# Sharing the edge-weight spread between ScalarE and VectorE, and reworking the expert phase: unrolled row gathers and adds, chunked weight loads, moved weight splits

A Trainium2 kernel in raw Bass, reviewed for correctness before it was run.

## The reference

~~~python
import numpy as np
import jax
import jax.numpy as jnp
def _softmax(x, axis=-1):
    return jax.nn.softmax(x, axis=axis)
def _gelu(x):
    return jax.nn.gelu(x, approximate=True)
def _silu(x):
    return jax.nn.silu(x)
def _sigmoid(x):
    return jax.nn.sigmoid(x)
def _layernorm(x, axis=-1, eps=1e-05):
    m = jnp.mean(x, axis=axis, keepdims=True)
    v = jnp.var(x, axis=axis, keepdims=True)
    return (x - m) / jnp.sqrt(v + eps)
def _scatter_add(tgt, idx, src, axis=0):
    return tgt.at[idx].add(src)
def _segment_sum(src, seg, n):
    return jax.ops.segment_sum(src, seg, n)
kernel_name = 'mk_gnn_ffn_d1_gnn_r32_c3d6ba'
def setup_inputs(seed: int=0):
    np.random.seed(seed)
    _w = jnp.asarray
    def _rec_inputs():
        import jax
        import jax.numpy as jnp
        _gk = jax.random.key(seed)
        x = -0.0006008 + 1.001 * jax.random.normal(jax.random.fold_in(_gk, 1), (3125, 256), jnp.float32)
        _s = jax.random.randint(jax.random.fold_in(_gk, 2), (25000,), 0, 3125, jnp.int32)
        _d = jax.random.randint(jax.random.fold_in(_gk, 3), (25000,), 0, 3125, jnp.int32)
        _loop = jnp.arange(3125, dtype=jnp.int32)
        src = jnp.concatenate([_s, _d, _loop])
        dst = jnp.concatenate([_d, _s, _loop])
        _o = jnp.argsort(dst, stable=True)
        src = src[_o]
        dst = dst[_o]
        edge_attr_64 = 5.96457e-05 + 0.999887 * jax.random.normal(jax.random.fold_in(_gk, 12), (53125, 64), jnp.float32)
        node_vec1 = jax.random.uniform(jax.random.fold_in(_gk, 13), (3125, 1), jnp.float32, 0.0, 0.999943)
        return (x, src, dst, edge_attr_64, node_vec1)
    x, src, dst, edge_attr_64, node_vec1 = _rec_inputs()
    def _L0_gnn_setup():
        import jax, jax.numpy as jnp
        import numpy as np
        N_NODES = 10000
        N_EDGES = 5000
        IN_FEATS = 256
        E_DIMS = 64
        NEG_SLOPE = 0.01
        key = jax.random.key(seed)
        ks = jax.random.split(key, 8)
        h = jax.random.normal(ks[0], (N_NODES, IN_FEATS), dtype=jnp.float32)
        w = jax.random.normal(ks[1], (N_EDGES, E_DIMS), dtype=jnp.float32)
        snorm_n = jax.random.uniform(ks[2], (N_NODES, 1), dtype=jnp.float32)
        edge_src = jax.random.randint(ks[3], (N_EDGES,), 0, N_NODES, dtype=jnp.int64)
        edge_dst = jax.random.randint(ks[4], (N_EDGES,), 0, N_NODES, dtype=jnp.int64)
        W_self = jax.random.normal(ks[5], (IN_FEATS, IN_FEATS), dtype=jnp.float32) * np.sqrt(2.0 / IN_FEATS)
        W_func = jax.random.normal(ks[6], (IN_FEATS, IN_FEATS), dtype=jnp.float32) * np.sqrt(2.0 / IN_FEATS)
        W_att = jax.random.normal(ks[7], (1, 2 * IN_FEATS + E_DIMS), dtype=jnp.float32) * np.sqrt(2.0 / (2 * IN_FEATS + E_DIMS))
        return {'h': h, 'w': w, 'snorm_n': snorm_n, 'edge_src': edge_src, 'edge_dst': edge_dst, 'W_self': W_self, 'W_func': W_func, 'W_att': W_att}
    _L0_gnn_all = _L0_gnn_setup()
    _L0_gnn_in = {k: v for k, v in _L0_gnn_all.items() if k in ('W_self', 'W_func', 'W_att')}
    del _L0_gnn_all
    def _L0_ffn_setup():
        import jax, jax.numpy as jnp
        import numpy as np
        N_EXPERTS = 8
        TOP_K = 2
        key = jax.random.key(seed)
        ks = jax.random.split(key, 5)
        B, T, C, E, H = (8, 64, 256, 8, 682)
        scale = 1.0 / np.sqrt(C)
        return {'x': jax.random.normal(ks[0], (B, T, C), dtype=jnp.float32), 'router_w': jax.random.normal(ks[1], (E, C), dtype=jnp.float32) * scale, 'w1': jax.random.normal(ks[2], (E, H, C), dtype=jnp.float32) * scale, 'w2': jax.random.normal(ks[3], (E, C, H), dtype=jnp.float32) * (1.0 / np.sqrt(H)), 'w3': jax.random.normal(ks[4], (E, H, C), dtype=jnp.float32) * scale}
    _L0_ffn_all = _L0_ffn_setup()
    _L0_ffn_in = {k: v for k, v in _L0_ffn_all.items() if k in ('router_w', 'w1', 'w2', 'w3')}
    del _L0_ffn_all
    return {'x': x, 'src': src, 'dst': dst, 'edge_attr_64': edge_attr_64, 'node_vec1': node_vec1, 'L0_gnn_W_self': _L0_gnn_in['W_self'], 'L0_gnn_W_func': _L0_gnn_in['W_func'], 'L0_gnn_W_att': _L0_gnn_in['W_att'], 'L0_ffn_router_w': _L0_ffn_in['router_w'], 'L0_ffn_w1': _L0_ffn_in['w1'], 'L0_ffn_w2': _L0_ffn_in['w2'], 'L0_ffn_w3': _L0_ffn_in['w3']}
def reference(x, src, dst, edge_attr_64, node_vec1, L0_gnn_W_self, L0_gnn_W_func, L0_gnn_W_att, L0_ffn_router_w, L0_ffn_w1, L0_ffn_w2, L0_ffn_w3):
    import jax
    import jax.numpy as jnp
    def _L0_gnn_ref(h, w, snorm_n, edge_src, edge_dst, W_self, W_func, W_att):
        import jax, jax.numpy as jnp
        import numpy as np
        N_NODES = 10000
        N_EDGES = 5000
        IN_FEATS = 256
        E_DIMS = 64
        NEG_SLOPE = 0.01
        N = h.shape[0]
        h_s = h @ W_self.T
        z = h @ W_func.T
        concat_z = jnp.concatenate([z[edge_src], z[edge_dst], w], axis=-1)
        e = jax.nn.leaky_relu(concat_z @ W_att.T, negative_slope=NEG_SLOPE)[:, 0]
        m = jax.ops.segment_max(e, edge_dst, num_segments=N)
        e_exp = jnp.exp(e - m[edge_dst])
        denom = jax.ops.segment_sum(e_exp, edge_dst, num_segments=N)
        alpha = e_exp / denom[edge_dst]
        agg = jax.ops.segment_sum(alpha[:, None] * z[edge_src], edge_dst, num_segments=N)
        h_new = h_s + agg
        deg = jax.ops.segment_sum(jnp.ones_like(e), edge_dst, num_segments=N)
        h_new = jnp.where(deg[:, None] > 0, h_new, h)
        h_new = jax.nn.relu(h_new)
        return h + h_new
    def _L0_ffn_ref(x, router_w, w1, w2, w3):
        import jax, jax.numpy as jnp
        import numpy as np
        N_EXPERTS = 8
        TOP_K = 2
        B, T, C = x.shape
        flat = x.reshape(-1, C)
        logits = flat @ router_w.T
        probs = jax.nn.softmax(logits, axis=-1)
        topk_probs, topk_idx = jax.lax.top_k(probs, TOP_K)
        topk_probs = topk_probs / (jnp.sum(topk_probs, axis=-1, keepdims=True) + 1e-09)
        onehot = jax.nn.one_hot(topk_idx, N_EXPERTS, dtype=flat.dtype)
        gates = jnp.einsum('nk,nke->ne', topk_probs, onehot)
        h1 = jnp.einsum('nc,ehc->neh', flat, w1)
        h3 = jnp.einsum('nc,ehc->neh', flat, w3)
        h = jax.nn.silu(h1) * h3
        y = jnp.einsum('neh,ech->nec', h, w2)
        out = jnp.einsum('ne,nec->nc', gates, y)
        return out.reshape(B, T, C)
    x = x + _L0_gnn_ref(_layernorm(x, axis=-1), edge_attr_64, node_vec1, src, dst, L0_gnn_W_self, L0_gnn_W_func, L0_gnn_W_att)
    x = x + _L0_ffn_ref(_layernorm(x, axis=-1)[None], L0_ffn_router_w, L0_ffn_w1, L0_ffn_w2, L0_ffn_w3)[0]
    return x
_drawn_inputs = setup_inputs
def setup_inputs(seed=0):
    import zlib
    import numpy as np
    out = dict(_drawn_inputs(seed))
    spreads = {}
    factors = {}
    for name, (base, spread) in spreads.items():
        noise = np.random.default_rng([zlib.crc32(name.encode()), seed]).standard_normal(out[name].shape)
        drawn = base * np.exp(spread * noise) if base else spread * noise
        out[name] = jnp.asarray(drawn.astype(out[name].dtype))
    for name, factor in factors.items():
        out[name] = (out[name] * factor).astype(out[name].dtype)
    return out
~~~

## The kernel before

This version passed the check below.

Parts that the change does not touch are left out, as marked.

~~~python
from contextlib import ExitStack
import concourse.bass as bass
from concourse import mybir
P = 128
N, C, EDGES, EF = 3125, 256, 53125, 64
E, H = 8, 682
TILES = -(-N // P)
NP = TILES * P
G = 512
KG = G // P
LOADS = 8
GROUPS = -(-EDGES // (LOADS * G)) * LOADS
RING = 4
PAIRS = GROUPS * TILES
PAD_DST = TILES * P
AHEAD = 12
BATCH = 4
BC = BATCH * KG
WIN = 40
PAIR = 2 * G
SETTLED = 12
BEHIND = SETTLED // BATCH + 2
W_RING = 5
W_GROUPS = 4
W_LOADS = GROUPS // W_GROUPS
PARTS = ((0, 16), (16, 40), (40, 72), (72, GROUPS))
PART_AT = (0, 0, 9, 20)
COPY_AT = (0, 7, 18, 29)
PART_LOADS = [(a // W_GROUPS, b // W_GROUPS) for a, b in PARTS]
VECTORS_AT = {**{n + 2: n for n in range(10, 23)}, 30: 23, 31: 24, 32: 25}
X_LOADS = ((0, 1), (1, 2), (3, 4), (7, 6), (13, 6), (19, 6))
BLOCKS = [(a, min(G, NP - a)) for a in range(0, NP, G)]
ZR = C + 2
TR = C + E
X_SLOTS = TILES * C // (KG * ZR)
KC = C // P
HC = [(a, min(P, H - a)) for a in range(0, H, P)]
NH = len(HC)
HA = 3 * P
HB = H - HA
REST = HC[-1][1]
HALF_P = P // 2
HPAD = NH * P
W1_AT, W3_AT, W2_AT = 0, KC * H, 2 * KC * H
WE = W2_AT + NH * C
RAW = 3
PIECES = ((0, 2 * WE // 3), (2 * WE // 3, WE))
SLOTS = (2 * N + E * (P - 1)) // P
DUMP = NP
OUT_ROWS = NP + P
NODE_RING = AHEAD // BATCH
SUM_LAG = 4
IX_RING = 2 * RING
SLOPE = 0.01
QE = GROUPS * G // P
EXPERTS_AFTER = (44,)
PEEL = 3
SP_PEEL = 4
S2 = 2 * TILES
RE = TILES * E
LATE = max(S2 * SLOTS + H + 2 * HPAD + NH * P + 2 * C, KC * NP)
EPS = 1e-5
MASKED = -1e30
NO_MAX = -1e26
assert GROUPS <= P and PAIRS % LOADS == 0 and AHEAD % BATCH == 0 and GROUPS % BATCH == 0
assert SLOTS % RING == 0 and GROUPS % 2 == 0 and SETTLED % BATCH == 0
def build(nc, x, src, src_batch, dst, dst_by_edge, dst_ends, mark_rows, wt, w_func, w_func_t, w_self_t, att_nodes, att_edge,
          router, experts, out):
    fp32, i32, bf16, fp32r = mybir.dt.float32, mybir.dt.int32, mybir.dt.bfloat16, mybir.dt.float32r
    ALU, ACT, AX = mybir.AluOpType, mybir.ActivationFunctionType, mybir.AxisListType
    ztab = nc.dram_tensor("ztab", [NP, ZR], fp32, kind="Internal").ap()
    marks_tab = nc.dram_tensor("marks_tab", [2, QE + 2, P], fp32, kind="Internal").ap()
    ttab = nc.dram_tensor("ttab", [NP, TR], fp32, kind="Internal").ap()
    with ExitStack() as ctx:
        def sb(name, shape, dt=fp32):
            return ctx.enter_context(nc.sbuf_tensor(name, shape, dt))
        def sem(name):
            return ctx.enter_context(nc.semaphore(name))
        with nc.sbuf_tensor("early", [P, 5, WE], fp32) as early:
# ... lines 80 to 82 left out
        W = sb("W", [P, RAW, WE])
# ... lines 84 to 105 left out
        logits = sb("logits", [P, TILES * E])
        first_of = sb("first_of", [1, 2, GROUPS], i32)
        flag = sb("flag", [1, 1], i32)
        split_next = sb("split_next", [1, SLOTS], i32)
        expert_of = sb("expert_of", [1, SLOTS], i32)
        slot_rows = sb("slot_rows", [P, SLOTS * 2], i32)
        row_ix = sb("row_ix", [P, IX_RING, 2], i32)
        xg = sb("xg", [P, RING, TR])
        tick = sb("tick", [P, 1])
        def carve(region, at, shape, dt=fp32):
            n = 1
            for d in shape:
                n *= d
# ... lines 119 to 187 left out
        wf_nat, o = carve(W[:, 2, :], 0, [KC, C])
        Wf = W[:, :, :].rearrange("p e w -> p (e w)")
        vec_in, o = carve(Wf, 0, [W_RING, W_GROUPS // 2 * G])
        prob_hot, o = carve(Wf, max(o, WE), [3, KG * P])
        here_first, o = carve(Wf, o, [GROUPS])
        here_next, o = carve(Wf, o, [GROUPS])
        dst_neg, o = carve(Wf, o, [QE])
        run_max, o = carve(Wf, o, [4 * P])
        marks_c, o = carve(Wf, o, [4 * P])
        assert o <= 2 * WE
        run_marks = [marks_ab[:, 0, :], marks_ab[:, 1, :], marks_c]
        xg_words = xg[:, :, :].rearrange("p a b -> p (a b)")
        att_pad, o = carve(xg_words, 0, [2 * GROUPS])
# ... lines 201 to 272 left out
        ps = [ctx.enter_context(nc.psum_tensor(f"bank{b}", [P, 512], fp32)) for b in range(8)]
# ... lines 274 to 344 left out
        slots_ready = sem("slots_ready")
        experts_in = [sem(f"experts_in{k}") for k in range(RAW)]
        raw_in = sem("raw_in")
        hi_split = sem("hi_split")
        lo_split = [sem(f"lo_split{p}") for p in range(2)]
        finish_over = sem("finish_over")
        ix_ready = sem("ix_ready")
        row_gathered = [sem(f"row_gathered{k}") for k in range(RING)]
        xT_psum = sem("xT_psum")
        xT_ready = sem("xT_ready")
        xT_lo_ready = sem("xT_lo_ready")
        up_a_psum = sem("up_a_psum")
        up_b_psum = sem("up_b_psum")
# ... lines 358 to 369 left out
        with ExitStack() as way:
            def way_sem(name):
                return way.enter_context(nc.semaphore(name))
# ... lines 373 to 384 left out
            top_ready = way_sem("top_ready")
            below_ready = way_sem("below_ready")
            prob_ready = way_sem("prob_ready")
            neg_ready = way_sem("neg_ready")
            dist_ready = way_sem("dist_ready")
            hot_prob = way_sem("hot_prob")
            sums_psum = way_sem("sums_psum")
            sums_added = way_sem("sums_added")
            next_added = way_sem("next_added")
            run_marks_in = [way_sem(f"run_marks_in{k}") for k in range(AHEAD // BATCH)]
        with ExitStack() as way:
            def way_sem(name):
                return way.enter_context(nc.semaphore(name))
# ... lines 398 to 417 left out
        block = ctx.enter_context(nc.Block())
        def run(eng, total, ring, peel, stages):
            def turn(r, k):
                for lag, stage in stages:
# ... lines 422 to 436 left out
        def at_least(t, n):
            return not isinstance(t, int) or t >= n
        def held(eng):
            eng.sem_inc(passed[str(eng.engine)], 1)
        def cols(t, n, width=None):
            return bass.ds(t * n, n if width is None else width)
        def group(n):
# ... lines 444 to 450 left out
        def old_max(s):
            return scal[:, bass.ds(s // GROUPS * 3 + 2, 1)]
        def raw(e, piece):
            a, b = PIECES[piece]
            return Wf[:, bass.ds((e % RAW) * WE + a, b - a)]
        def split(e, part, piece):
            a, b = PIECES[piece]
            return split_w[:, bass.ds((e % 2) * (2 * WE) + (part * WE + a), b - a)]
        def split_hi(eng, e):
            for piece in range(2):
                nc.scalar.activation(split(e, 0, piece), raw(e, piece), ACT.Copy).then_inc(hi_split, 1)
        def split_lo(eng, v, e, piece):
            eng.wait_ge(hi_split, 2 * e + (1 + piece))
            if not isinstance(e, int):
                eng.wait_ge(lo_split[piece], e)
                held(eng)
            v.tensor_tensor(split(e, 1, piece), raw(e, piece), split(e, 0, piece).bitcast(fp32), ALU.subtract)\
                .then_inc(lo_split[piece], 1)
        def at_new_expert(eng, t, work):
            if isinstance(t, int) and t == 0:
                return
            e = eng.value_load(split_next[0:1, bass.ds(t, 1)], min_val=0, max_val=E - 1)
            with eng.If(e > 0):
                eng.wait_ge(y_psum, t)
                work(e)
        def once(eng, value):
            return value if isinstance(value, int) else eng.snap(value)
        def branch(eng, in_order, general):
            eng.wait_ge(way_ready, 1)
            bad_at = eng.value_load(flag[0:1, 0:1], min_val=0, max_val=1)
            with eng.If(bad_at == 0):
                in_order()
            with eng.Else():
                general()
        def batch(k, r):
            return r * (AHEAD // BATCH) + k // BATCH
        def pair_no(k, r):
# ... lines 488 to 495 left out
        def uses(k):
            return (TILES - k + NODE_RING - 1) // NODE_RING
        def window(eng, t):
            return eng.value_load(first_of[0:1, 0, bass.ds(t, 1)], min_val=0, max_val=NP - WIN)
        def tile_at(eng, t):
            return eng.value_load(first_of[0:1, 1, bass.ds(t, 1)], min_val=0, max_val=(TILES - 1) * ZR)
        @block.sync
        def _(sp):
# ... lines 504 to 507 left out
            for n, (t, m) in enumerate(X_LOADS):
# ... lines 509 to 511 left out
                if n == 2:
                    sp.dma_start(dst_int, dst_by_edge).then_inc(dst_in_now, 16)
                    sp.dma_start(first_of[:, :, :], dst_ends).then_inc(dst_in_now, 16)
                    sp.dma_start(first_i, dst_ends[:, 0, :].to_broadcast([P, GROUPS])).then_inc(dst_in_now, 16)
# ... lines 516 to 562 left out
            def in_order():
# ... lines 564 to 579 left out
                def marks_load(t, k, r):
# ... lines 581 to 586 left out
                    for i, (of, lo) in enumerate(((0, 0), (0, 1), (1, 2), (1, 1))):
                        sp.dma_start(run_marks[slot][0:BC, i * P:(i + 1) * P],
                                     marks_tab[of, bass.ds(b * BC + lo, BC), :]).then_inc(run_marks_in[slot], 16)
                run(sp, GROUPS, AHEAD, SP_PEEL, [(0, src_load), (0, vectors_later), (0, marks_load),
                                                 (SETTLED + 13, tiled(node_load))])
# ... lines 592 to 594 left out
            def general():
                later_vectors(W_LOADS)
                sp.wait_ge(edge_score_ready, len(PARTS))
                def load(n, k, r):
                    g = group(n)
# ... lines 600 to 616 left out
            for e in range(RAW):
                sp.wait_ge(experts_in[e], 16)
                sp.sem_inc(raw_in, 1)
            sp.wait_ge(logit_ready, TILES)
# ... lines 621 to 623 left out
            sp.wait_ge(gates_ready, 1)
            sp.dma_start(ttab[:, C:TR].rearrange("(t p) e -> p t e", p=P), gates).then_inc(gates_stored, 16)
            sp.wait_ge(gates_stored, 16)
            for e in range(RAW, E):
                for piece in range(2):
                    sp.wait_ge(lo_split[piece], e + 1 - RAW)
                sp.dma_start(W[:, e % RAW, :], experts[e, :, :]).then_inc(experts_in[e % RAW], 16)
                sp.wait_ge(experts_in[e % RAW], 16 * (e // RAW + 1))
                sp.sem_inc(raw_in, 1)
            sp.wait_ge(dump_stored, 16)
            sp.wait_ge(y_added, 16 * SLOTS)
        @block.gpsimd
        def _(pool):
            nc.gpsimd.memset(att_pad, 0.0).then_inc(att_padded, 1)
            nc.gpsimd.memset(mirror[:, :], 0.0).then_inc(blank, 1)
            nc.gpsimd.memset(ident[:, :], 0.0).then_inc(blank, 1)
            nc.gpsimd.memset(before[:, :], 1.0).then_inc(blank, 1)
            nc.gpsimd.memset(ones[:, :], 1.0).then_inc(pool_consts, 1)
            pool.wait_ge(blank, 3)
            nc.gpsimd.affine_select(out=ident[:, :], in_=ident[:, :], compare_op=ALU.not_equal, fill=1.0,
# ... lines 644 to 646 left out
            nc.gpsimd.affine_select(out=mirror[:, :], in_=mirror[:, :], compare_op=ALU.not_equal, fill=1.0,
                                    base=1 - P, pattern=[[1, P]], channel_multiplier=1).then_inc(pool_consts, 1)
            nc.gpsimd.iota(io_i, pattern=[[1, P]], base=0, channel_multiplier=0).then_inc(pool_consts, 1)
            nc.gpsimd.iota(io_n, pattern=[[P, TILES]], base=0, channel_multiplier=1).then_inc(pool_consts, 1)
            nc.gpsimd.iota(io_t, pattern=[[P, TILES]], base=P, channel_multiplier=0).then_inc(pool_consts, 1)
            nc.gpsimd.memset(zero_rows[:, :], 0.0).then_inc(pool_consts, 1)
            nc.gpsimd.memset(rows[:, :, C + 1:ZR], 1.0).then_inc(ones_set, 1)
            pool.wait_ge(z_stored, 16 * len(BLOCKS))
            def in_order():
                def gather(t, k, r):
# ... lines 657 to 660 left out
                    if at_least(t, AHEAD):
                        pool.wait_ge(sums_psum, t - AHEAD + 1)
                    held(pool)
                    for c in range(KG):
# ... lines 665 to 670 left out
            def general():
                pool.wait_ge(edge_score_ready, len(PARTS))
                def gather(n, k, r):
                    if at_least(n, LOADS):
# ... lines 675 to 687 left out
            branch(pool, in_order, general)
            pool.wait_ge(x2_ready, TILES)
            nc.gpsimd.iota(io_slot, pattern=[[1, SLOTS]], base=0, channel_multiplier=0).then_inc(late_ramps, 1)
            nc.gpsimd.iota(io_p, pattern=[[0, 1]], base=1, channel_multiplier=1).then_inc(late_ramps, 1)
            nc.gpsimd.iota(io_e, pattern=[[1, E]], base=-E, channel_multiplier=0).then_inc(late_ramps, 1)
            pool.wait_ge(finish_over, 1)
            for piece in range(2):
                split_lo(pool, nc.gpsimd, 0, piece)
            pool.wait_ge(gates_stored, 16)
            pool.wait_ge(dump_stored, 16)
            for k in range(NODE_RING):
                pool.wait_ge(both_stored[k], 32 * uses(k))
            pool.wait_ge(slots_ready, 1)
            def add(t, k, r):
                pool.wait_ge(y_ready, t + 1)
                if at_least(t, 1):
                    pool.wait_ge(y_added, 16 * t)
                held(pool)
                nc.gpsimd.indirect_dma_start(
                    out=out, out_offset=bass.IndirectOffsetOnAxis(ap=row_ix[:, k, 1:2], axis=0),
                    in_=y_out[:, k % 2, :], in_offset=None, compute_op=ALU.add).then_inc(y_added, 16)
            def gather_rows(t, k, r):
                nc.gpsimd.tensor_copy(row_ix[:, k, :], slot_rows[:, cols(t, 2)]).then_inc(ix_ready, 1)
                pool.wait_ge(ix_ready, t + 1)
                held(pool)
                nc.gpsimd.indirect_dma_start(
                    out=xg[:, k % RING, :], out_offset=None, in_=ttab,
                    in_offset=bass.IndirectOffsetOnAxis(ap=row_ix[:, k, 0:1], axis=0))\
                    .then_inc(row_gathered[k % RING], 16)
            def lo_piece(t, k, r):
                at_new_expert(pool, t, lambda e: split_lo(pool, nc.gpsimd, e, 1))
            def second_expert(t, k, r):
                if isinstance(t, int) and t == RING - 1:
                    for piece in range(2):
                        split_lo(pool, nc.gpsimd, 1, piece)
            run(pool, SLOTS, IX_RING, 1, [(4, add), (0, gather_rows), (0, second_expert), (3, lo_piece)])
        @block.scalar
        def _(act):
            act.wait_ge(eps_ready, 1)
            def root(t):
                act.wait_ge(stats_ready, t + 1)
                nc.scalar.activation(std[:, t:t + 1], mv2a[:, t, 1:2], ACT.Sqrt, bias=eps[:, 0:1]).then_inc(std_ready, 1)
            def hnT_copy(t):
                act.wait_ge(hnT_psum, t + 1)
# ... lines 732 to 766 left out
            def share_of(j, k, r):
# ... lines 768 to 770 left out
                nc.scalar.activation(share, acc[:, cols(j, ZR, C)], ACT.Copy,
                                     scale=inv_den[:, cols(j, 1)]).then_inc(share_ready, 1)
            def aggT_copy(j, k, r):
                act.wait_ge(aggT_psum, j + 1)
# ... lines 775 to 777 left out
            def idle_of(j, k, r):
# ... lines 779 to 782 left out
                nc.scalar.activation(idle[:, k, :], hn_in[:, k, :], ACT.Copy,
                                     scale=no_edge[:, cols(j, 1)]).then_inc(idle_ready, 1)
            def std2(j, k, r):
                act.wait_ge(stats2_ready, j + 1)
                nc.scalar.activation(norm2[:, k, 0:1], mv2[:, k, 1:2], ACT.Sqrt, bias=eps[:, 0:1])\
                    .then_inc(std2_ready, 1)
            def hn_second(j, k, r):
# ... lines 790 to 793 left out
                nc.scalar.activation(hn[:, k, :], x2[:, k, :], ACT.Identity, bias=norm2[:, k, 2:3],
                                     scale=norm2[:, k, 1:2]).then_inc(hn2_ready, 1)
            def hn2T_copy(j, k, r):
                act.wait_ge(hn2T_psum, j + 1)
# ... lines 798 to 800 left out
            def x2_store(j, k, r):
                act.wait_ge(x2_ready, j + 1)
                act.dma_start(out[cols(j, P), :], x2[:, k, :]).then_inc(both_stored[k], 16)
            def hn2_store(j, k, r):
                act.wait_ge(hn2_ready, j + 1)
                act.dma_start(ttab[cols(j, P), 0:C], hn[:, k, :]).then_inc(both_stored[k], 16)
            def in_order():
                def later_scores(t, k, r):
                    for part in range(1, len(PARTS)):
                        if isinstance(t, int) and t == COPY_AT[part]:
                            scores_copy(part)
                def back_copy(t, k, r):
                    if k % BATCH:
                        return
                    act.wait_ge(runs_back, batch(k, r) + 1)
                    if at_least(t, BATCH):
                        act.wait_ge(top_ready, batch(k, r))
                    nc.scalar.activation(back_sb, ps[4][:, 0:2 * BC], ACT.Copy).then_inc(back_ready, 1)
                def exps(t, k, r):
                    if k % BATCH:
                        return
                    act.wait_ge(below_ready, batch(k, r) + 1)
                    nc.scalar.activation(prob[:, k * KG:k * KG + BC], below, ACT.Exp).then_inc(prob_ready, 1)
                    act.wait_ge(prob_ready, batch(k, r) + 1)
                    nc.scalar.activation(prob_neg[:, k * KG:k * KG + BC], prob[:, k * KG:k * KG + BC], ACT.Copy,
                                         scale=-1.0).then_inc(neg_ready, 1)
                def distance(t, k, r):
                    for c in range(KG):
                        last = nc.scalar.activation(dist[:, k % 2, c * P:(c + 1) * P], iota_row[:, :], ACT.Abs,
                                                    bias=dst_neg[:, cols(t * KG + c, 1)], scale=1.0)
                    last.then_inc(dist_ready, 1)
                def spread(t, k, r):
                    act.wait_ge(neg_ready, batch(k, r) + 1)
                    act.wait_ge(dist_ready, t + 1)
                    if at_least(t, 3):
                        act.wait_ge(sums_psum, t - 2)
                    for c in range(KG):
                        at = k * KG + c
                        last = nc.scalar.activation(prob_hot[:, k % 3, c * P:(c + 1) * P], dist[:, k % 2, c * P:(c + 1) * P],
                                                    ACT.Relu, bias=prob[:, at:at + 1], scale=prob_neg[:, at:at + 1])
                    last.then_inc(hot_prob, 1)
                run(act, GROUPS, AHEAD, PEEL, [(7, exps), (7, spread), (6, back_copy), (6, distance), (0, later_scores),
                                               (SETTLED + 12, tiled(aggT_copy)), (SETTLED + 10, tiled(share_of)),
# ... lines 844 to 846 left out
            def general():
                for part in range(1, len(PARTS)):
                    scores_copy(part)
                def q_copy(s, k, r):
                    if at_least(s, RING):
                        act.wait_ge(scores_psum, s - RING + 1)
                    act.wait_ge(q_of_load, s + 1)
                    nc.scalar.activation(q_step[:, k, :], q[:, cols(s % LOADS, KG)], ACT.Copy).then_inc(q_ready, 1)
                def exps(s, k, r):
                    b = k % 2
# ... lines 857 to 859 left out
                    nc.scalar.activation(e_hi[:, b, :], score[:, b, :], ACT.Exp, bias=bias[:, b, 0:1],
                                         scale=1.0).then_inc(exps_done, 1)
                    nc.scalar.activation(e_lo[:, b, :], score[:, b, :], ACT.Exp, bias=bias[:, b, 1:2],
                                         scale=SLOPE).then_inc(exps_done, 1)
                    if at_least(s, RING):
                        act.wait_ge(acc_done, s - RING + 1)
                    nc.scalar.activation(corr[:, k:k + 1], bias[:, b, 2:3], ACT.Exp).then_inc(exps_done, 1)
                def probT_copy(s, k, r):
                    act.wait_ge(probT_psum, s + 1)
# ... lines 869 to 882 left out
            act.wait_ge(slots_ready, 1)
            def hi_parts(t, k, r):
                def work(e):
                    act.wait_ge(raw_in, e + 1)
                    split_hi(act, e)
                at_new_expert(act, t, work)
            def xT_copy(t, k, r):
                act.wait_ge(xT_psum, t + 1)
                if at_least(t, 2):
                    act.wait_ge(up_b_psum, t - 1)
                nc.scalar.activation(xT_hi[:, (k % 2) * C:(k % 2 + 1) * C], ps[4][:, 0:C], ACT.Copy)\
                    .then_inc(xT_ready, 1)
            def silu_first(t, k, r):
                if at_least(t, 1):
                    act.wait_ge(hid_a_ready, t)
                act.wait_ge(up_a_psum, t + 1)
                nc.scalar.activation(s_act[:, 0:HA], ps[0][:, 0:HA], ACT.Silu).then_inc(silu_a, 1)
            def hidT_copy(t, k, r):
                act.wait_ge(hidT_psum, t + 1)
                if at_least(t, 1):
                    act.wait_ge(y_psum, t)
                nc.scalar.activation(hidT_hi[:, 0:4 * P], ps[6][:, 0:4 * P], ACT.Copy).then_inc(hidT_hi_ready, 1)
                nc.scalar.activation(hidT_hi[:, 4 * P:6 * P], ps[7][:, 0:2 * P], ACT.Copy).then_inc(hidT_hi_ready, 1)
            def silu_second(t, k, r):
                if at_least(t, 1):
                    act.wait_ge(hid_b_ready, 2 * t)
                act.wait_ge(up_b_psum, t + 1)
                nc.scalar.activation(s_act[:, HA:H], ps[2][:, 0:HB], ACT.Silu).then_inc(silu_b, 1)
            run(act, SLOTS, RING, 1, [(2, hi_parts), (1, silu_first), (2, hidT_copy), (0, xT_copy), (1, silu_second)])
        @block.tensor
        def _(pe):
            mm, tr = nc.tensor.matmul, nc.tensor.transpose
            pe.wait_ge(pool_consts, 4)
            pe.wait_ge(att_in, 16 * 2)
            for m in range(KC):
# ... lines 918 to 1014 left out
            def in_order():
                def later_scores(t, k, r):
                    for part in range(1, len(PARTS)):
                        if isinstance(t, int) and 0 <= t - PART_AT[part] < PART_LOADS[part][1] - PART_LOADS[part][0]:
# ... lines 1019 to 1021 left out
                def score_rows_of(t, k, r):
# ... lines 1023 to 1026 left out
                    if at_least(t, BATCH):
                        pe.wait_ge(runs_ready, batch(k, r))
                    for i, (lo, order) in enumerate(((0, ident), (1, ident), (2, mirror), (1, mirror))):
                        last = mm(ps[0][0:BC, i * P:(i + 1) * P], e_ring[:, at + lo:at + lo + BC], order[:, :],
                                  start=True, stop=True)
                    last.then_inc(rows_psum, 1)
                def runs_T(t, k, r):
                    if k % BATCH:
                        return
                    pe.wait_ge(runs_ready, batch(k, r) + 1)
                    if at_least(t, BATCH):
                        pe.wait_ge(back_ready, batch(k, r))
                    if at_least(t, BEHIND * BATCH):
                        pe.wait_ge(aggT_ready, batch(k, r) - BEHIND + 1)
                    for i in range(2):
                        last = mm(ps[4][:, i * BC:(i + 1) * BC], run_max[0:BC, (2 * i + 1) * P:(2 * i + 2) * P],
                                  ident[0:BC, 0:BC], start=True, stop=True)
                    last.then_inc(runs_back, 1)
                def mirror_back(t, k, r):
                    if k % BATCH:
                        return
                    pe.wait_ge(back_ready, batch(k, r) + 1)
                    mm(ps[5][:, 0:BC], mirror[:, :], back_sb[:, BC:2 * BC], start=True, stop=True).then_inc(mirrored, 1)
                def share_behind(j, k, r):
                    rows_back = j + BEHIND
                    pe.wait_ge(back_ready, min(rows_back, GROUPS // BATCH) if isinstance(j, int) else rows_back)
                    share_T(j, k, r)
                def weighted(t, k, r):
                    u = pair_no(k, r)
                    pe.wait_ge(hot_prob, t + 1)
                    if k % 2 == 0 and at_least(u, 2):
                        pe.wait_ge(sums_added, u - 1)
                        pe.wait_ge(next_added, u - 1)
                    for c in range(KG):
                        last = mm(ps[2 + k // 2 % 2][:, 0:ZR], prob_hot[:, k % 3, c * P:(c + 1) * P], zg[:, k * KG + c, :],
                                  start=(k % 2 == 0 and c == 0), stop=(k % 2 == 1 and c == KG - 1))
                    last.then_inc(sums_psum, 1)
                run(pe, GROUPS, AHEAD, PEEL, [(4, score_rows_of), (8, weighted), (6, mirror_back),
                                              (SETTLED + 11, tiled(share_behind)), (SETTLED + 13, tiled(node_parts)),
                                              (SETTLED + 19, tiled(hn2_T)), (SETTLED + 21, tiled(logits_of)),
                                              (5, runs_T), (0, later_scores)])
            def general():
                for part in range(1, len(PARTS)):
                    for n in range(*PART_LOADS[part]):
                        scores_of(n)
                    scores_back(part)
                pe.wait_ge(edge_score_ready, len(PARTS))
                def scores(s, k, r):
                    pe.wait_ge(q_ready, s + 1)
# ... lines 1076 to 1169 left out
        def _(dve):
# ... lines 1171 to 1234 left out
            v.tensor_scalar(valid[:, :], node_id[:, :], float(N), None, ALU.is_lt)
            v.tensor_scalar(first_at, first_i, P - 1, None, ALU.bitwise_and)
            link(v.tensor_scalar(dst_int[:, 2, :], here, P - 1, None, ALU.bitwise_and))
            v.tensor_copy(first_f, first_at)
            link(v.tensor_scalar(first_of[0:1, 1, :], first_of[0:1, 0, :], 7, None, ALU.logical_shift_right))
            v.tensor_scalar(first_of[0:1, 1, :], first_of[0:1, 1, :], float(ZR), None, ALU.mult)
            v.tensor_scalar(dst_neg, dst_int[:, 2, :], -1.0, None, ALU.mult)
            v.tensor_scalar(here_first, first_f, node_id[:, 0:1], None, ALU.is_le)
            link(v.tensor_scalar(here_next, first_f, node_id[:, 0:1], None, ALU.is_gt))
            dve.wait_ge(row_int_in, 16)
            for i in range(2):
                link(v.tensor_tensor(row_marks[0:GROUPS, i, :], row_int[0:GROUPS, 2 * i, :], row_int[0:GROUPS, 2 * i + 1, :],
                                     ALU.not_equal))
                v.tensor_scalar(row_marks[0:GROUPS, i, :], row_marks[0:GROUPS, i, :], MASKED, None, ALU.mult)\
                    .then_inc(row_marks_ready, 1)
            v.memset(tick[:, :], 0.0).then_inc(early_free, 1)
            dve.wait_ge(s2_spread, len(BLOCKS))
            def scores_kept(part):
                a, b = PARTS[part]
# ... lines 1254 to 1258 left out
            def den_of(j, k, r):
                den = acc[:, bass.ds(j * ZR + (C + 1), 1)]
                v.tensor_scalar(has_edge[:, cols(j, 1)], den, 0.0, None, ALU.is_gt)
                v.tensor_scalar(no_edge[:, cols(j, 1)], den, 0.0, None, ALU.is_le)
                v.tensor_scalar(den_col[:, cols(j, 1)], den, 1e-30, None, ALU.max).then_inc(den_clear, 1)
                dve.wait_ge(den_clear, j + 1)
                v.reciprocal(inv_den[:, cols(j, 1)], den_col[:, cols(j, 1)]).then_inc(den_ready, 1)
            def x_plus_hn(j, k, r):
                dve.wait_ge(x_loaded[k], 48 * (r + 1))
# ... lines 1268 to 1298 left out
            def in_order():
# ... lines 1300 to 1316 left out
                def plus_s1(t, k, r):
# ... lines 1318 to 1321 left out
                    v.tensor_tensor(hot, near, dst_rel[:, cols(t, KG)].unsqueeze(2).to_broadcast([P, KG, WIN]),
                                    ALU.is_equal).then_inc(hot_ready, 1)
                def s2_at(t, k, r):
                    dve.wait_ge(hot_ready, t + 1)
# ... lines 1326 to 1347 left out
                    if k % BATCH:
                        return
                    b = batch(k, r)
                    dve.wait_ge(back_ready, b + 1)
                    dve.wait_ge(mirrored, b + 1)
                    v.tensor_tensor(seg_max, back_sb[:, 0:BC], ps[5][:, 0:BC], ALU.max).then_inc(top_ready, 1)
                def shifted_down(t, k, r):
                    if k % BATCH:
                        return
                    dve.wait_ge(top_ready, batch(k, r) + 1)
                    v.tensor_tensor(below, e_ring[:, 1 + k * KG:1 + k * KG + BC], seg_max, ALU.subtract)\
                        .then_inc(below_ready, 1)
                def add_sums(t, k, r):
# ... lines 1361 to 1363 left out
                    at = tile_at(dve, t - 1)
                    dve.wait_ge(sums_psum, t + 1)
                    if isinstance(t, int) and t == 1:
                        dve.wait_ge(ones_set, 2)
# ... lines 1368 to 1370 left out
                    for to, of, done in ((at, here_first, sums_added), (at + ZR, here_next, next_added)):
                        v.scalar_tensor_tensor(acc[:, bass.ds(to, ZR)], ps[2 + k // 2 % 2][:, 0:ZR], of[:, cols(t - 1, 1)],
                                               acc[:, bass.ds(to, ZR)], ALU.mult, ALU.add).then_inc(done, 1)
                def settled_den(j, k, r):
                    pairs = j * (BATCH // 2) + SETTLED // 2
# ... lines 1376 to 1380 left out
                run(dve, GROUPS, AHEAD, PEEL, [(5, runs), (7, largest), (0, plus_s1), (7, shifted_down), (9, add_sums),
                                               (0, s2_at), (SETTLED + 9, tiled(settled_den)),
                                               (SETTLED + 14, tiled(where_edge)), (0, s2_sum),
                                               (SETTLED + 13, tiled(x_plus_hn)), (SETTLED + 14, tiled(residual)),
                                               (0, plus_s2), (SETTLED + 15, tiled(stats2)), (SETTLED + 17, tiled(inv_std2)),
                                               (0, leaky), (SETTLED + 15, tiled(mean_var2)),
                                               (SETTLED + 17, tiled(neg_mean2)), (SETTLED + 22, tiled(logit_copy)),
                                               (0, later_scores)])
                v.memset(tick[:, :], 0.0).then_inc(stream_over, 1)
            def general():
                for part in range(1, len(PARTS)):
                    scores_kept(part)
                dve.wait_ge(ones_set, 2)
                v.memset(scal_by_tile[:, :, 2], NO_MAX).then_inc(scal_set, 1)
# ... lines 1395 to 1545 left out
            pair = slot_rows[:, :].rearrange("p (t c) -> p t c", c=2)
            v.tensor_copy(pair[:, :, 0], tok)
            link(v.tensor_copy(pair[:, :, 1], row_f))
            link(v.memset(hid[:, :, H:HPAD], 0.0))
            dve.wait_ge(gates_stored, 16)
            v.memset(tick[:, :], 0.0).then_inc(slots_ready, 1)
            def hid_first(t, k, r):
                dve.wait_ge(silu_a, t + 1)
                v.tensor_tensor(hid[:, k % 2, 0:HA], s_act[:, 0:HA], ps[1][:, 0:HA], ALU.mult)\
                    .then_inc(hid_a_ready, 1)
            def hid_second(t, k, r):
                dve.wait_ge(silu_b, t + 1)
                v.tensor_tensor(hid[:, k % 2, H + HALF_P - REST:H + HALF_P], s_act[:, H - REST:H], ps[3][:, HB - REST:HB],
                                ALU.mult).then_inc(hid_b_ready, 1)
                v.tensor_tensor(hid[:, k % 2, HA:H], s_act[:, HA:H], ps[3][:, 0:HB], ALU.mult)\
                    .then_inc(hid_b_ready, 1)
            def xT_low(t, k, r):
                dve.wait_ge(xT_ready, t + 1)
                at = slice((k % 2) * C, (k % 2 + 1) * C)
                v.tensor_tensor(xT_lo[:, at], ps[4][:, 0:C], xT_hi[:, at].bitcast(fp32), ALU.subtract)\
                    .then_inc(xT_lo_ready, 1)
            def hidT_low(t, k, r):
                if at_least(t, 1):
                    dve.wait_ge(y_psum, t)
# ... lines 1570 to 1575 left out
                v.tensor_tensor(low, ps[7][HALF_P:P, P:2 * P], low.bitcast(fp32), ALU.subtract)\
                    .then_inc(hidT_lo_ready, 1)
            def lo_piece(t, k, r):
                at_new_expert(dve, t, lambda e: split_lo(dve, v, e, 0))
            def gated(t, k, r):
# ... lines 1581 to 1584 left out
                e = once(dve, e + (k * TR + C))
                v.tensor_scalar(y_part[:, :], ps[5][:, C:2 * C], xg_flat[:, bass.ds(e, 1)], None, ALU.mult)\
                    .then_inc(y_half, 1)
                dve.wait_ge(y_half, t + 1)
                v.scalar_tensor_tensor(y_out[:, k % 2, :], ps[5][:, 0:C], xg_flat[:, bass.ds(e, 1)], y_part[:, :],
                                       ALU.mult, ALU.add).then_inc(y_ready, 1)
            run(dve, SLOTS, RING, 1, [(2, lo_piece), (1, hid_first), (2, hidT_low), (0, xT_low), (1, hid_second),
                                      (2, gated)])
def kernel(x, src, dst, edge_attr_64, node_vec1, L0_gnn_W_self, L0_gnn_W_func, L0_gnn_W_att,
           L0_ffn_router_w, L0_ffn_w1, L0_ffn_w2, L0_ffn_w3):
    import numpy as np
    import concourse.bacc as bacc
    from concourse.bass_utils import run_bass_kernel_spmd
# ... lines 1598 to 1637 left out
    args = [nc.dram_tensor(k, a.shape, mybir.dt.from_np(a.dtype), kind="ExternalInput").ap()
            for k, a in arrays.items()]
    out = nc.dram_tensor("out_rows", (OUT_ROWS, C), mybir.dt.float32, kind="ExternalOutput").ap()
# ... lines 1641 to 1644 left out
~~~

## The change

The change takes load off the busiest engines. In the edge stream ScalarE builds two of the four weighted one-hot blocks per group, and VectorE builds the other two with one compare-and-multiply each. In the expert phase the GpSimd loop is fully unrolled so that gathers and adds index `slot_rows` directly, without a copy into `row_ix`. Later expert weights arrive in eight waited chunks, expert 0's low split moves to VectorE, and later splits run further behind the slots they follow.

~~~diff
--- before.py
+++ after.py
@@ -18,8 +18,9 @@
 BC = BATCH * KG
 WIN = 40
 PAIR = 2 * G
 SETTLED = 12
+BY_ACT = 2
 BEHIND = SETTLED // BATCH + 2
 W_RING = 5
 W_GROUPS = 4
 W_LOADS = GROUPS // W_GROUPS
@@ -44,14 +45,14 @@
 W1_AT, W3_AT, W2_AT = 0, KC * H, 2 * KC * H
 WE = W2_AT + NH * C
 RAW = 3
 PIECES = ((0, 2 * WE // 3), (2 * WE // 3, WE))
+CHUNKS = [(i * WE // 8, (i + 1) * WE // 8) for i in range(8)]
 SLOTS = (2 * N + E * (P - 1)) // P
 DUMP = NP
 OUT_ROWS = NP + P
 NODE_RING = AHEAD // BATCH
 SUM_LAG = 4
-IX_RING = 2 * RING
 SLOPE = 0.01
 QE = GROUPS * G // P
 EXPERTS_AFTER = (44,)
 PEEL = 3
@@ -108,9 +109,8 @@
         flag = sb("flag", [1, 1], i32)
         split_next = sb("split_next", [1, SLOTS], i32)
         expert_of = sb("expert_of", [1, SLOTS], i32)
         slot_rows = sb("slot_rows", [P, SLOTS * 2], i32)
-        row_ix = sb("row_ix", [P, IX_RING, 2], i32)
         xg = sb("xg", [P, RING, TR])
         tick = sb("tick", [P, 1])
         def carve(region, at, shape, dt=fp32):
             n = 1
@@ -190,9 +190,9 @@
         vec_in, o = carve(Wf, 0, [W_RING, W_GROUPS // 2 * G])
         prob_hot, o = carve(Wf, max(o, WE), [3, KG * P])
         here_first, o = carve(Wf, o, [GROUPS])
         here_next, o = carve(Wf, o, [GROUPS])
-        dst_neg, o = carve(Wf, o, [QE])
+        dst_at, o = carve(Wf, o, [QE])
         run_max, o = carve(Wf, o, [4 * P])
         marks_c, o = carve(Wf, o, [4 * P])
         assert o <= 2 * WE
         run_marks = [marks_ab[:, 0, :], marks_ab[:, 1, :], marks_c]
@@ -347,9 +347,8 @@
         raw_in = sem("raw_in")
         hi_split = sem("hi_split")
         lo_split = [sem(f"lo_split{p}") for p in range(2)]
         finish_over = sem("finish_over")
-        ix_ready = sem("ix_ready")
         row_gathered = [sem(f"row_gathered{k}") for k in range(RING)]
         xT_psum = sem("xT_psum")
         xT_ready = sem("xT_ready")
         xT_lo_ready = sem("xT_lo_ready")
@@ -387,8 +386,9 @@
             prob_ready = way_sem("prob_ready")
             neg_ready = way_sem("neg_ready")
             dist_ready = way_sem("dist_ready")
             hot_prob = way_sem("hot_prob")
+            hot_prob_too = way_sem("hot_prob_too")
             sums_psum = way_sem("sums_psum")
             sums_added = way_sem("sums_added")
             next_added = way_sem("next_added")
             run_marks_in = [way_sem(f"run_marks_in{k}") for k in range(AHEAD // BATCH)]
@@ -463,8 +463,10 @@
             eng.wait_ge(hi_split, 2 * e + (1 + piece))
             if not isinstance(e, int):
                 eng.wait_ge(lo_split[piece], e)
                 held(eng)
+            elif e > 0:
+                eng.wait_ge(lo_split[piece], e)
             v.tensor_tensor(split(e, 1, piece), raw(e, piece), split(e, 0, piece).bitcast(fp32), ALU.subtract)\
                 .then_inc(lo_split[piece], 1)
         def at_new_expert(eng, t, work):
             if isinstance(t, int) and t == 0:
@@ -626,10 +628,11 @@
             sp.wait_ge(gates_stored, 16)
             for e in range(RAW, E):
                 for piece in range(2):
                     sp.wait_ge(lo_split[piece], e + 1 - RAW)
-                sp.dma_start(W[:, e % RAW, :], experts[e, :, :]).then_inc(experts_in[e % RAW], 16)
-                sp.wait_ge(experts_in[e % RAW], 16 * (e // RAW + 1))
+                for n, (a, b) in enumerate(CHUNKS):
+                    sp.dma_start(W[:, e % RAW, a:b], experts[e, :, a:b]).then_inc(experts_in[e % RAW], 16)
+                    sp.wait_ge(experts_in[e % RAW], 16 * (1 + len(CHUNKS) * (e // RAW - 1) + n + 1))
                 sp.sem_inc(raw_in, 1)
             sp.wait_ge(dump_stored, 16)
             sp.wait_ge(y_added, 16 * SLOTS)
         @block.gpsimd
@@ -690,10 +693,8 @@
             nc.gpsimd.iota(io_slot, pattern=[[1, SLOTS]], base=0, channel_multiplier=0).then_inc(late_ramps, 1)
             nc.gpsimd.iota(io_p, pattern=[[0, 1]], base=1, channel_multiplier=1).then_inc(late_ramps, 1)
             nc.gpsimd.iota(io_e, pattern=[[1, E]], base=-E, channel_multiplier=0).then_inc(late_ramps, 1)
             pool.wait_ge(finish_over, 1)
-            for piece in range(2):
-                split_lo(pool, nc.gpsimd, 0, piece)
             pool.wait_ge(gates_stored, 16)
             pool.wait_ge(dump_stored, 16)
             for k in range(NODE_RING):
                 pool.wait_ge(both_stored[k], 32 * uses(k))
@@ -701,27 +702,25 @@
             def add(t, k, r):
                 pool.wait_ge(y_ready, t + 1)
                 if at_least(t, 1):
                     pool.wait_ge(y_added, 16 * t)
-                held(pool)
                 nc.gpsimd.indirect_dma_start(
-                    out=out, out_offset=bass.IndirectOffsetOnAxis(ap=row_ix[:, k, 1:2], axis=0),
+                    out=out, out_offset=bass.IndirectOffsetOnAxis(ap=slot_rows[:, 2 * t + 1:2 * t + 2], axis=0),
                     in_=y_out[:, k % 2, :], in_offset=None, compute_op=ALU.add).then_inc(y_added, 16)
             def gather_rows(t, k, r):
-                nc.gpsimd.tensor_copy(row_ix[:, k, :], slot_rows[:, cols(t, 2)]).then_inc(ix_ready, 1)
-                pool.wait_ge(ix_ready, t + 1)
-                held(pool)
+                if at_least(t, RING):
+                    pool.wait_ge(y_ready, t - RING + 1)
                 nc.gpsimd.indirect_dma_start(
-                    out=xg[:, k % RING, :], out_offset=None, in_=ttab,
-                    in_offset=bass.IndirectOffsetOnAxis(ap=row_ix[:, k, 0:1], axis=0))\
-                    .then_inc(row_gathered[k % RING], 16)
+                    out=xg[:, k, :], out_offset=None, in_=ttab,
+                    in_offset=bass.IndirectOffsetOnAxis(ap=slot_rows[:, 2 * t:2 * t + 1], axis=0))\
+                    .then_inc(row_gathered[k], 16)
             def lo_piece(t, k, r):
                 at_new_expert(pool, t, lambda e: split_lo(pool, nc.gpsimd, e, 1))
             def second_expert(t, k, r):
                 if isinstance(t, int) and t == RING - 1:
                     for piece in range(2):
                         split_lo(pool, nc.gpsimd, 1, piece)
-            run(pool, SLOTS, IX_RING, 1, [(4, add), (0, gather_rows), (0, second_expert), (3, lo_piece)])
+            run(pool, SLOTS, RING, SLOTS // RING, [(0, gather_rows), (4, add), (0, second_expert), (5, lo_piece)])
         @block.scalar
         def _(act):
             act.wait_ge(eps_ready, 1)
             def root(t):
@@ -824,18 +823,18 @@
                     act.wait_ge(prob_ready, batch(k, r) + 1)
                     nc.scalar.activation(prob_neg[:, k * KG:k * KG + BC], prob[:, k * KG:k * KG + BC], ACT.Copy,
                                          scale=-1.0).then_inc(neg_ready, 1)
                 def distance(t, k, r):
-                    for c in range(KG):
+                    for c in range(BY_ACT):
                         last = nc.scalar.activation(dist[:, k % 2, c * P:(c + 1) * P], iota_row[:, :], ACT.Abs,
-                                                    bias=dst_neg[:, cols(t * KG + c, 1)], scale=1.0)
+                                                    bias=dst_at[:, cols(t * KG + c, 1)], scale=-1.0)
                     last.then_inc(dist_ready, 1)
                 def spread(t, k, r):
                     act.wait_ge(neg_ready, batch(k, r) + 1)
                     act.wait_ge(dist_ready, t + 1)
                     if at_least(t, 3):
                         act.wait_ge(sums_psum, t - 2)
-                    for c in range(KG):
+                    for c in range(BY_ACT):
                         at = k * KG + c
                         last = nc.scalar.activation(prob_hot[:, k % 3, c * P:(c + 1) * P], dist[:, k % 2, c * P:(c + 1) * P],
                                                     ACT.Relu, bias=prob[:, at:at + 1], scale=prob_neg[:, at:at + 1])
                     last.then_inc(hot_prob, 1)
@@ -907,9 +906,9 @@
                 if at_least(t, 1):
                     act.wait_ge(hid_b_ready, 2 * t)
                 act.wait_ge(up_b_psum, t + 1)
                 nc.scalar.activation(s_act[:, HA:H], ps[2][:, 0:HB], ACT.Silu).then_inc(silu_b, 1)
-            run(act, SLOTS, RING, 1, [(2, hi_parts), (1, silu_first), (2, hidT_copy), (0, xT_copy), (1, silu_second)])
+            run(act, SLOTS, RING, 1, [(3, hi_parts), (1, silu_first), (2, hidT_copy), (0, xT_copy), (1, silu_second)])
         @block.tensor
         def _(pe):
             mm, tr = nc.tensor.matmul, nc.tensor.transpose
             pe.wait_ge(pool_consts, 4)
@@ -1053,8 +1052,9 @@
                     share_T(j, k, r)
                 def weighted(t, k, r):
                     u = pair_no(k, r)
                     pe.wait_ge(hot_prob, t + 1)
+                    pe.wait_ge(hot_prob_too, t + 1)
                     if k % 2 == 0 and at_least(u, 2):
                         pe.wait_ge(sums_added, u - 1)
                         pe.wait_ge(next_added, u - 1)
                     for c in range(KG):
@@ -1237,9 +1237,9 @@
             link(v.tensor_scalar(dst_int[:, 2, :], here, P - 1, None, ALU.bitwise_and))
             v.tensor_copy(first_f, first_at)
             link(v.tensor_scalar(first_of[0:1, 1, :], first_of[0:1, 0, :], 7, None, ALU.logical_shift_right))
             v.tensor_scalar(first_of[0:1, 1, :], first_of[0:1, 1, :], float(ZR), None, ALU.mult)
-            v.tensor_scalar(dst_neg, dst_int[:, 2, :], -1.0, None, ALU.mult)
+            v.tensor_copy(dst_at, dst_int[:, 2, :])
             v.tensor_scalar(here_first, first_f, node_id[:, 0:1], None, ALU.is_le)
             link(v.tensor_scalar(here_next, first_f, node_id[:, 0:1], None, ALU.is_gt))
             dve.wait_ge(row_int_in, 16)
             for i in range(2):
@@ -1350,8 +1350,17 @@
                     b = batch(k, r)
                     dve.wait_ge(back_ready, b + 1)
                     dve.wait_ge(mirrored, b + 1)
                     v.tensor_tensor(seg_max, back_sb[:, 0:BC], ps[5][:, 0:BC], ALU.max).then_inc(top_ready, 1)
+                def spread_rest(t, k, r):
+                    dve.wait_ge(prob_ready, batch(k, r) + 1)
+                    if at_least(t, 3):
+                        dve.wait_ge(sums_psum, t - 2)
+                    for c in range(BY_ACT, KG):
+                        at = k * KG + c
+                        last = v.tensor_scalar(prob_hot[:, k % 3, c * P:(c + 1) * P], iota_row[:, :],
+                                               dst_at[:, cols(t * KG + c, 1)], prob[:, at:at + 1], ALU.is_equal, ALU.mult)
+                    last.then_inc(hot_prob_too, 1)
                 def shifted_down(t, k, r):
                     if k % BATCH:
                         return
                     dve.wait_ge(top_ready, batch(k, r) + 1)
@@ -1384,9 +1393,9 @@
                                                (SETTLED + 13, tiled(x_plus_hn)), (SETTLED + 14, tiled(residual)),
                                                (0, plus_s2), (SETTLED + 15, tiled(stats2)), (SETTLED + 17, tiled(inv_std2)),
                                                (0, leaky), (SETTLED + 15, tiled(mean_var2)),
                                                (SETTLED + 17, tiled(neg_mean2)), (SETTLED + 22, tiled(logit_copy)),
-                                               (0, later_scores)])
+                                               (7, spread_rest), (0, later_scores)])
                 v.memset(tick[:, :], 0.0).then_inc(stream_over, 1)
             def general():
                 for part in range(1, len(PARTS)):
                     scores_kept(part)
@@ -1548,8 +1557,10 @@
             link(v.tensor_copy(pair[:, :, 1], row_f))
             link(v.memset(hid[:, :, H:HPAD], 0.0))
             dve.wait_ge(gates_stored, 16)
             v.memset(tick[:, :], 0.0).then_inc(slots_ready, 1)
+            for piece in range(2):
+                split_lo(dve, v, 0, piece)
             def hid_first(t, k, r):
                 dve.wait_ge(silu_a, t + 1)
                 v.tensor_tensor(hid[:, k % 2, 0:HA], s_act[:, 0:HA], ps[1][:, 0:HA], ALU.mult)\
                     .then_inc(hid_a_ready, 1)
@@ -1587,9 +1598,9 @@
                     .then_inc(y_half, 1)
                 dve.wait_ge(y_half, t + 1)
                 v.scalar_tensor_tensor(y_out[:, k % 2, :], ps[5][:, 0:C], xg_flat[:, bass.ds(e, 1)], y_part[:, :],
                                        ALU.mult, ALU.add).then_inc(y_ready, 1)
-            run(dve, SLOTS, RING, 1, [(2, lo_piece), (1, hid_first), (2, hidT_low), (0, xT_low), (1, hid_second),
+            run(dve, SLOTS, RING, 1, [(1, hid_first), (2, hidT_low), (0, xT_low), (1, hid_second), (3, lo_piece),
                                       (2, gated)])
 def kernel(x, src, dst, edge_attr_64, node_vec1, L0_gnn_W_self, L0_gnn_W_func, L0_gnn_W_att,
            L0_ffn_router_w, L0_ffn_w1, L0_ffn_w2, L0_ffn_w3):
     import numpy as np
~~~

## The check

The check is the build for the chip, then a run in the instruction-level simulator with its race detector on. The run must end, and the outputs must be finite and agree with the reference within bounds. The ways it can end:

A. it passes
B. a data race: two accesses to the same memory (SBUF, PSUM or DRAM) that nothing orders, a PSUM bank conflict among them
C. a semaphore race: a wait that different increments can meet, or an increment or clear that is not ordered with a wait and can change what the wait sees
D. deadlock or hang: instructions wait on each other for ever, whether the build finds the cycle, the simulator stops, or the run times out
E. NaN or inf turns up in an output or on the way
F. wrong values: finite, but they differ from the reference by more than the check allows
G. a read of memory that was never written or still holds another tile's data, or an access out of bounds
H. the build refuses the kernel: no space, an operand or instruction that the hardware rules do not allow, or a check of the builder such as low-precision accumulation
I. the chip stops the program with an error

## The review, before the run

**Edge stream, `prob_hot`.** ScalarE writes blocks 0 and 1, and VectorE writes blocks 2 and 3, so the columns are disjoint. PE waits for both `hot_prob` and `hot_prob_too` at `t + 1`, and each is raised once per group. Reuse after three groups is held on both writers by `sums_psum >= t - 2`, which means `weighted(t-3)` has finished.

**`prob`.** VectorE now reads it after `prob_ready >= batch + 1`, which is raised once per batch. The ring holds three batches. The overwrite by `exps` waits on `below_ready`, raised by `shifted_down(4b)` at VectorE step 4b+7. The last old read, `spread_rest(4(b-3)+3)`, is at step 4b-2, so it is ordered.

**Stream deadlock.**
- VectorE's end of step n needs `exps(n-7)`, the first stage of ScalarE step n. That needs `shifted_down(n-7)`, earlier in the same VectorE step.
- PE `weighted(n-8)` at step n needs the end of VectorE step n-1.
- `add_sums(n-9)` and `largest(n-7)` need PE step n-1.
- Every edge points backwards. The visible tiled lags also run producer before consumer: 21/22, 22/23, 23/24, 24/25.

**Values.** `(iota == dst) * prob` equals `relu(prob - prob*|dst-iota|)` for integers 0..127. `scale=-1.0` with bias `dst_at` gives the same distance. Both pointer scalars should be fp32: `dst_at` is carved with the default, and `prob`'s carve is not shown.

**`dst_at` in `Wf`.** The write is followed by a `link`, which orders VectorE's own later reads. VectorE's last read precedes `hot_prob_too`, hence the last `sums_psum`.

**Expert loads.** WE = 2728 + 1536 = 4264, so the chunks are exactly 533 wide. For e=3..5 the targets run 16·2 to 16·9; for e=6,7 they run 16·10 to 16·17. Each chunk is waited before the next, so only one is in flight per semaphore.

**`lo_split`.** VectorE raises both for expert 0. GpSimd raises both for expert 1, behind the new `elif e > 0: eng.wait_ge(lo_split[piece], e)`. After that VectorE owns piece 0 and GpSimd piece 1, each behind `>= e`. Counts cannot be met out of order. VectorE's expert 0 split follows `hi_split`, so raw data and space are ordered through ScalarE.

**Later split lags.** Let f be the first slot of the preceding expert.
- ScalarE splits at step f+3, after `silu_first(f+1)`.
- VectorE splits at step f+3, after `hid_first(f+2)`.
- GpSimd splits at step f+5, after an add that needs `gated(f+1)`, which itself sits behind `hid_second(f+2)`.
- One of experts 1 to 6 with one or two slots would therefore hang. Four slots suffice. The mean load is 6250/8 = 781 tokens, six or seven slots. The router draws are near balanced, so fewer than 385 tokens is not credible.

**`xg` ring.** `gather_rows` now precedes `add`, but it carries its own `y_ready >= t - RING + 1`. That covers PE's and VectorE's reads of slot t-4. `k` runs 0..3 and matches `row_gathered[k]`, and `k % 2` still matches `y_out`.

**`out` adds.** They stay serialised by `y_added >= 16*t`. The offsets in `slot_rows` are complete before `slots_ready`. `add(t)` comes at step t+4 and needs nothing from `gated(t+2)`, so there is no cycle. With integer `t`, the dropped `held` calls order nothing.

**Limits.** One semaphore goes (`ix_ready`) and one comes (`hot_prob_too`). SBUF shrinks by `row_ix`. `assert o <= 2 * WE` still holds because `dst_at` has `dst_neg`'s size.

**Least trusted place.** `run(pool, SLOTS, RING, SLOTS // RING, ...)` peels all 14 turns of 56 slots. The body of `run` is not shown. If it still traced its dynamic loop over an empty range, `slot_rows[:, 2 * t:2 * t + 1]` with a register `t` would probably be refused, or an extra trip would hang. The integer slices suggest that `run` handles the empty range. The second concern is the reduced slack for a very small expert.

Chances: A 77, B 5, C 4, D 5, E 1, F 2, G 1, H 4, I 1.

Forecast: A.

## The result

The version passed the check. It also gave the right result on a Trainium2 chip.

## An earlier try

An earlier version of this change failed with a semaphore race:

~~~text
SemaphoreRace: SP (I-983) waits for semaphore $192 lo_split0 >= 1, which can be met by DVE (I-17908) (incremented it to 1) and also by Pool (I-3196) (incremented it to 2): on hardware the wait may pass after either.
~~~

From that version to this one:

~~~diff
--- before.py
+++ after.py
@@ -458,18 +458,20 @@
             return split_w[:, bass.ds((e % 2) * (2 * WE) + (part * WE + a), b - a)]
         def split_hi(eng, e):
             for piece in range(2):
                 nc.scalar.activation(split(e, 0, piece), raw(e, piece), ACT.Copy).then_inc(hi_split, 1)
         def split_lo(eng, v, e, piece):
             eng.wait_ge(hi_split, 2 * e + (1 + piece))
             if not isinstance(e, int):
                 eng.wait_ge(lo_split[piece], e)
                 held(eng)
+            elif e > 0:
+                eng.wait_ge(lo_split[piece], e)
             v.tensor_tensor(split(e, 1, piece), raw(e, piece), split(e, 0, piece).bitcast(fp32), ALU.subtract)\
                 .then_inc(lo_split[piece], 1)
         def at_new_expert(eng, t, work):
             if isinstance(t, int) and t == 0:
                 return
             e = eng.value_load(split_next[0:1, bass.ds(t, 1)], min_val=0, max_val=E - 1)
             with eng.If(e > 0):
                 eng.wait_ge(y_psum, t)
                 work(e)
~~~

## Which parts matter

Each of these was run through the same check:

- the change without its part at lines 467 to 695 (from `v.tensor_tensor(split(e, 1, piece), raw(e, piece), split(e, 0, piece).`) of the kernel before: failed with a data race ("RaceCondition: Single-core race (core 0) / READ(W) without proper synchronization with prior op WRITE(W) that updates experts_in0 to 32, but this READ only waited on experts_in0 >= 16. The prior op is SDMA packets on HWDGE queue of SP (qSPDynamicHW) engines 0,1,2,3,4,5,6,7,8,9,10,11,12,13,14,15 (#266 on engine 0). / Prior Instruction I-984 :  SP DMACopy wait:S[lo_split1]>=1 out=[dt.float32@W_set:[[12792, 128], [1, 4264]]] in=[dt.float32@in_experts_set+1637376:[[4264, 128], [1, 4264]]] queue=qSPDynamicHW mode=Copy oob_is_err=True cce_op=AluOpType.bypass s")
- the change without its part at lines 1354 to 1591 (from `def shifted_down(t, k, r):`) of the kernel before: deadlocked ("DeadlockException: Deadlock detected! / simulate(): machine quiescent with 31 timeline(s) still parked — deadlock: /   core 0 I-1284: parked on SemWait { wait: SyncWait { sync_type: semaphore, id: 247, ant_name: Some("sums_psum"), wait_mode: sem_ge_imm, wait_value: Some(1), wait_reg: None }, receive_overhead_ns: 8 }")

## Why

**`lo_split` with two writers.** For piece p, `lo_split[p]` is raised first by VectorE (expert 0) and next by GpSimd (expert 1). After that VectorE raises piece 0 and GpSimd piece 1.

SP reloads a weight slot on `sp.wait_ge(lo_split[piece], e + 1 - RAW)`, so for e = 3 it waits for 1. That count must mean that expert 0's raw weights have been read. The line that ensures it is `elif e > 0: eng.wait_ge(lo_split[piece], e)`, which puts GpSimd's expert 1 split behind VectorE's expert 0 split.

The earlier try had the move but not this wait, and failed: SP's `lo_split0 >= 1` could be met by DVE or by Pool. `hi_split` alone does not help, because it follows ScalarE's copies and not VectorE's subtraction. Before the change both early splits stood on GpSimd, in its program order.

**Expert 0 must be split once.** VectorE now calls `split_lo(dve, v, 0, piece)` and GpSimd no longer does. The run without lines 467 to 695 keeps VectorE's call but restores GpSimd's, drops the `elif`, and restores the whole-expert load. It failed with a data race.

The prior write in that report has source offset 1637376 = 3 × 128 × 4264, which is expert 3 going into slot 0 behind `lo_split1>=1`. The reader had waited only for `experts_in0 >= 16`, the first load. This fits a second split of expert 0 reading slot 0 after the first split had released it. The printed text stops before it names the reader, so that last step is inferred.

**`hot_prob_too` needs its producer.** In `weighted`, `pe.wait_ge(hot_prob_too, t + 1)` stands before the matmuls, and the last matmul raises `sums_psum`. The run without lines 1354 to 1591 has no `spread_rest`, so nothing raises `hot_prob_too`. It also lacks VectorE's split of expert 0 and the new stage list of the expert loop, which come after the edge stream. PE stops at `weighted(0)`.

Further along, ScalarE's `act.wait_ge(sums_psum, t - 2)` asks for 1 at t = 3, and GpSimd's `pool.wait_ge(sums_psum, t - AHEAD + 1)` asks for 1 at t = 12. The report shows a timeline parked on `sums_psum` at wait value 1, but does not say whose it is. In the passing version VectorE raises `hot_prob_too` once per group.

**Stage order on VectorE.** `spread_rest` and `shifted_down` share lag 7. `shifted_down` comes first in the list and raises `below_ready`. ScalarE's `exps` answers with `prob_ready`, and `spread_rest` waits for that. If `spread_rest` stood ahead of `shifted_down`, VectorE would wait for a value that needs its own later instruction (not run).

**Reuse of `xg`.** `gather_rows` used to follow `add` in the stage list and borrowed its `y_ready` wait. It now comes first and carries `pool.wait_ge(y_ready, t - RING + 1)`. Without that line, slot t's gather could overwrite rows that `gated(t-4)` still reads (not run).

**Chunk counts.** The chunks are 533 columns wide. Targets run from 32 to 144 for e = 3, 4, 5 and from 160 to 272 for e = 6, 7. Each is waited for before the next chunk is issued, and for these experts `raw_in` rises after the eighth.

**Numbers.** For integers, `relu(prob - prob*dist)` and `(iota == dst) * prob` give the same value. At distance 0 both are `prob`; at 1 or more both are 0.

**Not settled.** Neither ablation isolates the chunking, the fully unrolled GpSimd loop or the new lags. The later splits (ScalarE and VectorE at lag 3, GpSimd at lag 5) need the expert before the one being split to hold enough slots. The pass covers the expert loads of the tested inputs, and no run with a very small expert is shown. Most of the body of `run` is left out above.

## On a chip

The simulator pass by itself does not show that another timing or another routing of tokens is safe. For this version a Trainium2 run also gave the right result, as the result states. The accumulate into `out` rests on `pool.wait_ge(y_added, 16 * t)` and on destination rows being unique within one DMA, which the Trainium skill's page "DMA: Bandwidth & Descriptors" requires; the lines that build those rows are not shown.

## The review in hindsight

The forecast was right. The deciding step was following `lo_split` through its writers: "GpSimd raises both for expert 1, behind the new `elif e > 0: eng.wait_ge(lo_split[piece], e)`", ending in "Counts cannot be met out of order." The earlier try shows that exactly this line separates a semaphore race from a pass. The deadlocked run agrees with the pairing of `hot_prob` with `hot_prob_too`, since without the producer PE cannot go on; that "each is raised once per group" rests on the code. The review also saw that `shifted_down` stands earlier in the same VectorE step.

One real weakness lies in the slack argument. "The router draws are near balanced, so fewer than 385 tokens is not credible" was asserted and not computed. Routing follows the GNN layer and a layer norm, so balance depends on those values and not on the router draw alone. The review was right that a tiny expert is the case to fear, but its dismissal rests on an estimate. The pass shows that the inputs tested did not hang, not what their expert loads were.

## What to carry to other kernels

When work moves from one engine to another, list every semaphore it raises and ask whether two engines now raise the same one; if so, check for every wait on it which increments can meet the value asked for, and order the raisers where the wait means one of them, as GpSimd's split of expert 1 here waits for VectorE's count. Check that the moved work is deleted at its old place, since a second copy can read a buffer that the first copy's increment has already released. For a new semaphore, find its producer and count its increments against the value that each wait asks for. A stage that is moved ahead of another must bring along any wait that it still needs and used to get from standing behind it.
